# A change to a kernel

A Trainium2 kernel in Tile for eight cores. Each change is traced through the code before it is run; then its result is given, and at the end why.

## The inputs

From the reference program:

~~~python
kernel_name = 'mk_xattn_ffn_d1_seqx_r4_61f9c6'
~~~

The reference program's inputs, by name, type and shape, before any split over the cores:

~~~text
x: bfloat16 [4, 1024, 256]
ctx_1024: bfloat16 [4, 77, 256]
L0_xattn_Wq: bfloat16 [256, 256]
L0_xattn_bq: bfloat16 [256]
L0_xattn_Wk: bfloat16 [256, 256]
L0_xattn_bk: bfloat16 [256]
L0_xattn_Wv: bfloat16 [256, 256]
L0_xattn_bv: bfloat16 [256]
L0_xattn_Wo: bfloat16 [256, 256]
L0_xattn_bo: bfloat16 [256]
L0_ffn_w_fc: bfloat16 [1024, 256]
L0_ffn_b_fc: bfloat16 [1024]
L0_ffn_w_proj: bfloat16 [256, 1024]
L0_ffn_b_proj: bfloat16 [256]
~~~

## The kernel

This version passes the check below.

~~~python
import numpy as np
import ml_dtypes
from concourse import mybir
from concourse.libnrt import PhysicalAddress, get_dma_mask_from_physical, logical_to_physical_core_id
from concourse.kernels.custom_comms.operand import DstId, remote_transfer
DT = mybir.dt
ALU = mybir.AluOpType
ACTF = mybir.ActivationFunctionType
AX = mybir.AxisListType
BF, F16, F32, I32 = DT.bfloat16, DT.float16, DT.float32, DT.int32
GROUPS = [list(range(8))]
NK = 77
GH = [6, 6, 4]
GOFF = [0, 512, 1024]
NT = 11
def tile_info():
    info = []
    for j in range(NT):
        g = min(j // 4, 2)
        c = j * 128 - GOFF[g]
        h0 = sum(GH[:g]) + c // NK
        info.append((g, c, min(h0, 13)))
    return info
INFO = tile_info()
def constants():
    p = np.arange(128)
    cb = np.zeros((128, 7, 160), np.float32)
    cb[p, 0, p] = 1.0
    cb[p, 1, 28 + p % 4] = -1.0
    cb[p, 1, 60 + p % 4] = -1.0
    cb[p, 2, 4 + p // 32] = -1.0
    cb[p, 2, 36 + p // 32] = -1.0
    cb[3, 3, :] = 1.0
    cb[4, 4, 64] = 1.0
    cb[5, 5, 64] = 1.0
    cb[2, 6, :] = 1.0
    ch = np.zeros((128, 176), np.float32)
    ch[p, p] = 1.0
    for j, (g, c, hb) in enumerate(INFO):
        f = c + p
        head = np.where(f < GH[g] * NK, sum(GH[:g]) + f // NK, -1)
        for i in range(3):
            ch[:, 128 + 3 * j + i] = head == hb + i
    for hl in range(6):
        ch[:96, 161 + hl] = p[:96] // 16 == hl
    kr = np.zeros((32, 1408), np.float32)
    for g in range(3):
        for hl in range(GH[g]):
            kr[sum(GH[:g]) + hl, GOFF[g] + hl * NK:GOFF[g] + (hl + 1) * NK] = 1.0
    cb = cb.astype(ml_dtypes.bfloat16)
    cc = np.concatenate([cb[:, 0, 0:128], ch.astype(np.float16).view(ml_dtypes.bfloat16)], axis=1)
    return cb[:, 1:7], cc, kr.astype(np.float16)
def input_shard_spec():
    eight = ("core_a", "core_b", "hbm")
    return {
        "x": (("core_a", "core_b"), "hbm", None),
        "ctx_1024": (("core_a", "core_b"), None, None),
        "L0_ffn_w_fc": (eight, None),
        "L0_ffn_b_fc": (eight,),
        "L0_ffn_w_proj": (None, eight),
    }
class Event:
    def __init__(self):
        self.time = None
TUNE = {}
class Thread:
    def __init__(self, gen, prio, ready):
        args = {k: v for k, v in gen.gi_frame.f_locals.items() if isinstance(v, (int, str))}
        self.key = gen.__name__ + "".join(" %s=%s" % kv for kv in sorted(args.items()))
        self.picks = 0
        prio += TUNE.get(self.key, 0)
        self.gen, self.prio, self.ready, self.last = gen, prio, ready, None
        self.req, self.value, self.done = None, None, Event()
class Planner:
    HOP = 180
    SAME = 130
    BIAS = 250
    NEAR = 150
    def __init__(self, banks):
        self.free = {e: 0 for e in ("PE", "DVE", "ACT", "POOL", "SP")}
        self.banks = banks
        self.at = [0] * len(banks)
        self.threads = []
        self.idle = None
    def spawn(self, gen, prio=0, ready=0):
        th = Thread(gen, prio, ready)
        self.threads.append(th)
        self.step(th)
        return th.done
    def step(self, th):
        while True:
            try:
                req = th.gen.send(th.value)
            except StopIteration:
                th.done.time = th.ready
                self.threads.remove(th)
                return
            th.value = None
            if req[0] == "pick":
                th.value = TUNE.get("%s#%d" % (th.key, th.picks), req[1])
                th.picks += 1
            elif req[0] == "free":
                self.at[req[1][1]] = th.ready
            elif req[0] == "set":
                req[1].time = th.ready
            elif req[0] == "delay":
                th.ready += req[1]
            elif req[0] == "at":
                th.ready = max(th.ready, req[1])
            elif req[0] == "spawn":
                th.value = [self.spawn(g, req[1], th.ready) for g in req[2]]
            else:
                th.req = req
                return
    def candidate(self, th):
        kind = th.req[0]
        if kind == "wait":
            if any(e.time is None for e in th.req[1:]):
                return None
            return max([th.ready] + [e.time for e in th.req[1:]])
        if kind == "bank":
            times = [t for t in self.at if t is not None]
            return max(th.ready, min(times)) if times else None
        if kind == "any":
            return self.choose(th)[3]
        return self.start(th, kind)
    def choose(self, th):
        only = TUNE.get("%s#%d" % (th.key, th.picks))
        opts = [(self.start(th, e), e, c) for e, c in th.req[1].items() if only in (None, e)]
        return min((t + c + (self.BIAS if e == "DVE" else 0), e, c, t) for t, e, c in opts)
    def start(self, th, eng):
        lat = 0
        if th.last is not None and not (th.last == eng == "PE"):
            lat = self.SAME if th.last == eng else self.HOP
        return max(th.ready + lat, self.free[eng])
    def run(self):
        while self.threads:
            groups = {}
            for th in self.threads:
                t = self.candidate(th)
                if t is not None:
                    kind = th.req[0]
                    if kind == "any":
                        kind = self.choose(th)[1]
                    groups.setdefault(kind, []).append((t, th.prio, th))
            assert groups, "planner stuck"
            kind = min(groups, key=lambda g: min(c[0] for c in groups[g]))
            first = min(c[0] for c in groups[kind])
            t, _, th = min((c for c in groups[kind] if c[0] <= first + self.NEAR), key=lambda c: (c[1], c[0]))
            kind = th.req[0]
            if kind == "wait":
                th.ready, th.last = t, "X"
            elif kind == "bank":
                k = min((v, i) for i, v in enumerate(self.at) if v is not None)[1]
                self.at[k] = None
                th.ready = t
                th.value = (self.banks[k], k)
            else:
                cost = th.req[1]
                if kind == "any":
                    _, kind, cost, t = self.choose(th)
                    th.value = kind
                    th.picks += 1
                if kind == "PE" and self.idle is not None:
                    self.idle(t - self.free[kind])
                th.ready = t + cost
                self.free[kind] = th.ready
                th.last = kind
            self.step(th)
def kernel(tc, ins, outs):
    nc = tc.nc
    cbn, chn, krn = constants()
    cbd = nc.inline_tensor(cbn, name="cbd")
    chd = nc.inline_tensor(chn, name="chd")
    krd = nc.inline_tensor(krn, name="krd")
    with (
        tc.sbuf_pool(name="const", bufs=1) as cp,
        tc.psum_pool(name="banks", bufs=1) as pp,
        tc.manual_schedule(),
    ):
        body(tc, ins, outs[0], cp, pp, cbd, chd, krd)
def PRIO(stage, i=0):
    base = {"norm": -100, "bcol": -95, "Wq": -90, "Wk": -90, "ctx": -85, "query": -80, "key": -70, "max": 0, "exp": 0,
            "maxg": 3, "table": 22, "weights": 15, "Wv": 5, "Wo": 6, "value": 2, "corr": 30, "attend": 1, "ffn": 40}
    step = {"norm": 6, "query": 8, "key": 1}
    return base[stage] + step.get(stage, 10) * i
def body(tc, ins, out, cp, pp, cbd, chd, krd):
    nc = tc.nc
    V, S, P, T, Y = nc.vector, nc.scalar, nc.gpsimd, nc.tensor, nc.sync
    banks = [pp.tile([128, 512], F32, name="bank%d" % i)[:] for i in range(8)]
    pl = Planner(banks[:7])
    ENG = {"DVE": nc.vector, "ACT": nc.scalar, "POOL": nc.gpsimd}
    def copy(e, out_, in_):
        (S.copy if e == "ACT" else ENG[e].tensor_copy)(out_, in_)
    warm = cp.tile([128, 512], BF, name="warm")
    V.memset(warm[:], 0.0)
    def idle(gap):
        for _ in range(int((gap - 150) // 260)):
            T.matmul(banks[7][:, 0:256], warm[:, 0:128], warm[:, 0:256], start=True, stop=True)
    def bc(ap2, k):
        return ap2.unsqueeze(2).to_broadcast([ap2.shape[0], ap2.shape[1], k])
    def vw(bank, dt, n):
        ap = bank[0]
        if dt != F32:
            ap = ap.bitcast(dt)
        return ap[:, 0:n]
    def tile(shape, dt, name):
        return cp.tile(shape, dt, name=name)
    cb = tile([128, 6, 160], BF, "cb")
    cc = tile([128, 304], BF, "cc")
    xt = [tile([128, 2, 256], BF, "xt%d" % h) for h in range(2)]
    ctxn = tile([NK, 256], BF, "ctxn")
    wraw = tile([128, 512], BF, "wraw")
    wnat = {nm: tile([128, 2, 256], BF, "nat" + nm) for nm in ("Wk", "Wq", "Wv", "Wo")}
    browA = tile([128, 288], BF, "browA")
    browB = tile([128, 256], BF, "browB")
    browC = tile([128, 256], BF, "browC")
    kb = tile([128, 1408], F16, "kb")
    def wload(eng, nm):
        eng.dma_start(out=wnat[nm][:], in_=ins["L0_xattn_" + nm][:, :].rearrange("(m p) k -> p m k", p=128))
    def bload(eng, br, i, key, n):
        eng.dma_start(out=br[i:i + 1, 0:n], in_=ins[key][:].unsqueeze(0))
    V.memset(browA[:], 0.0)
    V.memset(browB[:], 0.0)
    V.memset(browC[:], 0.0)
    xv = ins["x"][:, :, :].rearrange("b (p t) d -> p (b t) d", t=4)
    Y.dma_start(out=xt[0][:], in_=xv[:, 0:2, :])
    S.dma_start(out=xt[1][:], in_=xv[:, 2:4, :])
    P.dma_start(out=ctxn[:], in_=ins["ctx_1024"][:, :, :].rearrange("b s d -> (b s) d"))
    Y.dma_start(out=cc[:], in_=chd[:, :])
    wload(Y, "Wk")
    wload(Y, "Wq")
    bload(P, browA, 0, "L0_xattn_bk", 256)
    bload(P, browA, 1, "L0_xattn_bq", 256)
    Y.dma_start(out=kb[96:128, :], in_=krd[:, :])
    Y.dma_start(out=wraw[:, 0:256], in_=ins["L0_ffn_w_fc"][:, :])
    Y.dma_start(out=wraw[:, 256:512].rearrange("p (m k) -> p m k", m=2),
                in_=ins["L0_ffn_w_proj"][:, :].rearrange("(m p) k -> p m k", p=128))
    wload(Y, "Wv")
    Y.dma_start(out=cb[:], in_=cbd[:, :, :])
    bload(Y, browB, 2, "L0_xattn_bv", 256)
    bload(Y, browB, 3, "L0_xattn_bo", 256)
    wload(Y, "Wo")
    bload(Y, browC, 5, "L0_ffn_b_fc", 128)
    bload(Y, browC, 4, "L0_ffn_b_proj", 256)
    idb = cc[:, 0:128]
    ch = cc[:, 128:304].bitcast(F16)
    idh = ch[:, 0:128]
    vm = ch[:, 128:161].rearrange("p (j i) -> p j i", i=3)
    mk = ch[0:96, 161:167]
    wqT = tile([128, 2, 3, 128], BF, "wqT")
    V.memset(wqT[:], 0.0)
    sel0 = tile([128, 80], BF, "sel0")
    V.memset(sel0[:], 0.0)
    V.memset(sel0[0:1, :], 1.0)
    bcol = tile([128, 3], F32, "bcol")
    V.memset(bcol[:], 0.0)
    nhalf = tile([128, 4], F32, "nhalf")
    V.memset(nhalf[:], -0.5)
    V.memset(kb[0:96, :], 0.0)
    nmx = tile([128, 4, 128], F16, "nmx")
    V.memset(nmx[:], 0.0)
    nmx = [nmx[:, t, :] for t in range(4)]
    call = tile([128, 8, 128], BF, "call")
    cx = [call[:, t, :] for t in range(4)]
    chid = [call[:, 4 + t, :] for t in range(4)]
    cw = tile([128, 64], BF, "cw")
    vb0 = tile([128, 16, 17], F16, "vb0")
    for _ in range(7):
        T.matmul(banks[7], warm[:, 0:128], warm[:], start=True, stop=True)
    pl.free.update(PE=3300, DVE=2500, ACT=2700, POOL=2700, SP=7000)
    pl.idle = idle
    ev = {}
    def E(*key):
        return ev.setdefault(key, Event())
    def pow2c(amax, n, c, name, c0=0, width=64):
        e2 = tile([128, n], I32, name)
        yield ("DVE", 78)
        V.tensor_scalar(e2[:], amax.bitcast(I32), 0x7F800000, None, ALU.bitwise_and)
        e = yield ("any", {"DVE": 85, "POOL": 175 + 6.6 * n})
        ENG[e].tensor_scalar(c[:, 0:64].rearrange("p (r b) -> p r b", r=2)[:, :, c0:c0 + n],
                             e2[:].bitcast(F32).unsqueeze(1).to_broadcast([128, 2, n]), 2.0 ** -126, 24.0, ALU.max, ALU.mult)
    xnT = [tile([128, 2, 128], F16, "xnT%d" % t) for t in range(4)]
    qt = tile([128, 3, 512], F16, "qt")
    def norm1(t):
        yield ("at", 2550 + 400 * (t // 2))
        x = xt[t // 2][:, t % 2, :]
        st = tile([128, 6], F32, "l1st%d" % t)
        mv = tile([128, 2], F32, "l1mv%d" % t)
        rs = tile([128, 1], F32, "l1rs%d" % t)
        yield ("DVE", 331)
        V.bn_stats(st[:], x)
        yield ("DVE", 75)
        V.bn_aggr(mv[:], st[:])
        yield ("DVE", 69)
        V.tensor_scalar(rs[:], mv[:, 1:2], 1e-5, None, ALU.add)
        yield ("POOL", 505)
        P.tensor_tensor(rs[:], rs[:], nhalf[:, 0:1], ALU.pow)
        xn = tile([128, 256], F16, "xn%d" % t)
        yield ("DVE", 256)
        V.tensor_scalar(xn[:], x, mv[:, 0:1], rs[:], ALU.subtract, ALU.mult)
        b = yield ("bank",)
        ps = vw(b, F16, 256).rearrange("p (k r) -> p k r", k=2)
        yield ("PE", 130)
        for k in range(2):
            T.transpose(ps[:, k, :], xn[:, k * 128:(k + 1) * 128], idh)
        e = yield ("any", {"ACT": 264, "DVE": 198})
        copy(e, xnT[t][:], ps[:])
        yield ("free", b)
        yield ("set", E("xn", t))
    wT = {}
    def wtrans(nm, at):
        yield ("at", at)
        b = yield ("bank",)
        ps = vw(b, BF, 512).rearrange("p (k n) -> p k n", k=2)
        yield ("PE", 430 if nm in ("Wk", "Wq") else 260)
        for m in range(2):
            for k in range(2):
                T.transpose(ps[:, k, m * 128:(m + 1) * 128], wnat[nm][:, m, k * 128:(k + 1) * 128], idb)
        if nm == "Wq":
            e = yield ("any", {"ACT": 530, "DVE": 410})
            copy(e, wqT[:, :, 0:2, 0:96], ps[:, :, 0:192].rearrange("p k (g c) -> p k g c", g=2))
            copy(e, wqT[:, :, 2, 0:64], ps[:, :, 192:256])
        else:
            w = tile([128, 2, 256], BF, "T" + nm)
            e = yield ("any", {"ACT": 478, "DVE": 335})
            copy(e, w[:], ps[:])
            wT[nm] = w
        yield ("free", b)
        yield ("set", E(nm))
    ctxT = tile([128, 2, 256], BF, "ctxT")
    def ctxtr():
        yield ("at", 3350)
        b = yield ("bank",)
        ps = vw(b, BF, 2 * (NK + 1)).rearrange("p (k n) -> p k n", k=2)
        yield ("PE", 150)
        for k in range(2):
            T.transpose(ps[:, k, 0:NK], ctxn[:, k * 128:(k + 1) * 128], idb[0:NK, 0:NK])
        e = yield ("any", {"DVE": 370, "ACT": 520})
        for k in range(2):
            copy(e, ctxT[:, k, 0:3 * NK].rearrange("p (r n) -> p r n", r=3), ps[:, k, 0:NK].unsqueeze(1).to_broadcast([128, 3, NK]))
        yield ("free", b)
        yield ("set", E("ctx"))
    def bcols():
        yield ("at", 4300)
        b = yield ("bank",)
        ps = vw(b, F32, 18).rearrange("p (g i) -> p g i", g=3)[0:96]
        yield ("PE", 30)
        for g in range(3):
            T.matmul(ps[:, g, :], browA[:, 96 * g:96 * g + 96], idb[:, 0:6], start=True, stop=True)
        yield ("DVE", 70)
        V.tensor_scalar(bcol[0:96, 0:3], ps[:, :, 1], 0.25, None, ALU.mult)
        yield ("free", b)
        yield ("set", E("bcol"))
    def keys(g):
        yield ("at", 4300)
        yield ("wait", E("Wk"), E("ctx"))
        m = GH[g] * 16
        b = yield ("bank",)
        ps = vw(b, F32, NK)
        yield ("PE", 130)
        for k in range(2):
            T.matmul(ps[0:m, :], wT["Wk"][:, k, 96 * g:96 * g + m], ctxT[:, k, 0:NK], start=k == 0, stop=False)
        T.matmul(ps[0:m, :], browA[:, 96 * g:96 * g + m], sel0[:, 0:NK], start=False, stop=True)
        yield ("DVE", 65 + GH[g] * 81)
        V.tensor_tensor(kb[0:m, GOFF[g]:GOFF[g] + GH[g] * NK].rearrange("p (h k) -> p h k", k=NK),
                             ps[0:m, :].unsqueeze(1).to_broadcast([m, GH[g], NK]), bc(mk[0:m, 0:GH[g]], NK), ALU.mult)
        yield ("free", b)
        yield ("set", E("k", g))
    UNITS = [(0, 1), (1, 2), (2, 4)]
    def query(u, g):
        t0, t1 = UNITS[u]
        yield ("wait", E("Wq"), E("bcol"), *[E("xn", t) for t in range(t0, t1)])
        w = 128 * (t1 - t0)
        b = yield ("bank",)
        ps = vw(b, F32, w)
        yield ("PE", 1.05 * w)
        for t in range(t0, t1):
            for k in range(2):
                T.matmul(ps[:, 128 * (t - t0):128 * (t - t0) + 128], wqT[:, k, g, :], xnT[t][:, k, :], start=k == 0, stop=k == 1)
        e = yield ("any", {"ACT": 145 + 0.833 * w, "DVE": 130 + w})
        if e == "ACT":
            S.activation(qt[:, g, 128 * t0:128 * t1], ps, ACTF.Identity, bias=bcol[:, g:g + 1], scale=0.25)
        else:
            V.tensor_scalar(qt[:, g, 128 * t0:128 * t1], ps, 0.25, bcol[:, g:g + 1], ALU.mult, ALU.add)
        yield ("free", b)
        for t in range(t0, t1):
            yield ("set", E("q", t, g))
    def maxima(t):
        yield ("wait", *[E("max", t, g) for g in range(3)])
        b = yield ("bank",)
        ps = vw(b, F16, 128)
        yield ("PE", 60)
        T.transpose(ps, nmx[t], idh)
        e = yield ("any", {"DVE": 265, "ACT": 370})
        copy(e, qt[96:128, :, t * 128:(t + 1) * 128], ps[96:128, :].unsqueeze(1).to_broadcast([32, 3, 128]))
        yield ("free", b)
        yield ("set", E("m", t))
    def maxg(t, g):
        yield ("wait", E("q", t, g), E("k", g))
        n = GH[g] * NK
        b = yield ("bank",)
        ps = vw(b, F32, n)
        yield ("PE", n * 0.52)
        T.matmul(ps, qt[:, g, t * 128:(t + 1) * 128], kb[:, GOFF[g]:GOFF[g] + n], start=True, stop=True)
        yield ("DVE", 65 + n * 1.04)
        V.tensor_reduce(nmx[t][:, 96 + 6 * g:96 + 6 * g + GH[g]], ps.rearrange("p (h k) -> p h k", k=NK), AX.X, ALU.max, negate=True)
        yield ("free", b)
        yield ("set", E("max", t, g))
    pt = tile([128, NT, 512], F16, "pt")
    def exps(t):
        yield ("wait", E("m", t))
        done = yield ("spawn", PRIO("exp", t), [expq(t, j0) for j0 in range(0, NT, 4)])
        yield ("wait", *done)
        yield ("set", E("e", t))
    def expq(t, j0):
        n = min(4, NT - j0)
        b = yield ("bank",)
        ps = b[0].rearrange("p (j r) -> p j r", j=4)
        yield ("PE", 70 * n)
        for j in range(j0, j0 + n):
            T.matmul(ps[:, j - j0, :], kb[:, 128 * j:128 * j + 128], qt[:, INFO[j][0], 128 * t:128 * t + 128], start=True, stop=True)
        yield ("ACT", 50 + 107 * n)
        S.activation(pt[:, j0:j0 + n, 128 * t:128 * t + 128], ps[:, 0:n, :], ACTF.Exp)
        yield ("free", b)
    def table():
        yield ("wait", *[E("e", t) for t in range(4)])
        yield ("ACT", 1400)
        S.activation(warm[0:1, 510:511], warm[0:1, 511:512], ACTF.Gelu)
        yield ("set", E("table"))
    mine = tile([128, 640], BF, "mine")
    every = tile([128, 8, 640], BF, "every")
    def weights():
        yield ("at", 5300)
        wam = tile([128, 16], F32, "wam")
        yield ("DVE", 602)
        V.tensor_reduce(wam[:], wraw[:].rearrange("p (b k) -> p b k", k=32), AX.X, ALU.max, apply_absolute_value=True)
        yield from pow2c(wam[:], 16, cw, "ew")
        wc = cw[:, 0:16]
        wy = tile([128, 512], BF, "wy")
        wz = tile([128, 512], BF, "wz")
        yield ("POOL", 1000)
        P.tensor_tensor(wy[:].rearrange("p (b k) -> p b k", k=32), wraw[:].rearrange("p (b k) -> p b k", k=32), bc(wc, 32), ALU.add)
        yield ("POOL", 1330)
        P.tensor_tensor(wz[:, 0:256].rearrange("p (b k) -> p b k", k=32), wy[:, 0:256].rearrange("p (b k) -> p b k", k=32),
                        bc(wc[:, 0:8], 32), ALU.subtract)
        for m in range(2):
            P.tensor_tensor(wz[:, 256 + 128 * m:384 + 128 * m].rearrange("p (k b) -> p b k", b=4),
                            wy[:, 256 + 128 * m:384 + 128 * m].rearrange("p (b k) -> p b k", k=32),
                            bc(wc[:, 8 + 4 * m:12 + 4 * m], 32), ALU.subtract)
        b = yield ("bank",)
        ps = vw(b, BF, 512)
        yield ("PE", 260)
        for i in range(4):
            T.transpose(ps[:, i * 128:(i + 1) * 128], wz[:, i * 128:(i + 1) * 128], idb)
        yield ("ACT", 528)
        S.copy(mine[:, 0:256], ps[:, 0:256])
        S.copy(mine[:, 384:640], ps[:, 256:512])
        yield ("free", b)
        yield ("at", 7800)
        b = yield ("bank",)
        ps = vw(b, F32, 128)
        yield ("PE", 200)
        for k in range(2):
            T.matmul(ps, cb[:, 1, 4 - 4 * k:132 - 4 * k], mine[:, 128 * k:128 * k + 128], start=k == 0, stop=False)
        T.matmul(ps, cb[:, 4, 0:128], browC[:, 0:128], start=False, stop=True)
        yield ("ACT", 158)
        S.copy(mine[:, 256:384], ps)
        yield ("DVE", 202)
        V.tensor_tensor(mine[32:64, 256:384], ps[32:64, :], mine[32:64, 256:384], ALU.subtract)
        yield ("free", b)
        yield ("wait", E("entered"))
        yield ("POOL", 150)
        cc = group[1]
        cc.remote_dma_broadcast_einops(every[:], mine[:], remote_sem=cc.sems[0], repeat="R P f -> S P R f")
        cc.wait_inc(cc.sems[0], 16, acquire=[every[:]])
        yield ("delay", 4100)
        yield ("set", E("every"))
    vb = tile([128, NT, 3, 17], F16, "vb")
    def values():
        yield ("at", 6000)
        yield ("POOL", 100)
        group.append(tc.collective(replica_groups=GROUPS, shared_outs=[every[:]] + [r[:] for r in recv], sems=7))
        group.append(group[0].__enter__())
        yield ("set", E("entered"))
        yield ("POOL", 410)
        P.memset(vb0[:], 0.0)
        P.tensor_copy(vb[:, :, :, 16], vm)
        yield ("POOL", 920)
        P.memset(call[:], 0.0)
        P.memset(call[:, :, 64:65], 1.0)
        yield ("wait", E("Wv"), E("ctx"))
        done = yield ("spawn", PRIO("value"), [value(j0, n) for j0, n in ((0, 6), (6, 5))])
        yield ("wait", done[0])
        yield ("POOL", 166)
        P.tensor_copy(vb0[:, 0:3, :], vb[:, 0, :, :])
        yield ("wait", *done)
        yield ("set", E("vb"))
    def value(j0, n):
        b = yield ("bank",)
        ps = vw(b, F32, 288).rearrange("p (j i d) -> p j i d", j=6, i=3)
        yield ("PE", 75 * n)
        for j in range(j0, j0 + n):
            g, c, hb = INFO[j]
            for k in range(2):
                T.matmul(ps[:, j - j0, :, :], ctxT[:, k, c % NK:c % NK + 128], wT["Wv"][:, k, hb * 16:hb * 16 + 48], start=k == 0, stop=False)
            T.matmul(ps[:, j - j0, :, :], cb[:, 5, 0:128], browB[:, hb * 16:hb * 16 + 48], start=False, stop=True)
        yield ("DVE", 370)
        V.tensor_tensor(vb[:, j0:j0 + n, :, 0:16].rearrange("p j i d -> p (j i) d"), ps[:, 0:n].rearrange("p j i d -> p (j i) d"),
                        bc(vm[:, j0:j0 + n, :].rearrange("p j i -> p (j i)"), 16), ALU.mult)
        yield ("free", b)
    sp = tile([128, 256], BF, "sp")
    def corr():
        yield ("wait", E("every"))
        b = yield ("bank",)
        ps = vw(b, F32, 256)
        for k0 in (0, 2, 4, 6):
            yield ("PE", 263)
            for k in (k0, k0 + 1):
                T.matmul(ps, cb[:, 0, 28 - 4 * k:156 - 4 * k], every[:, k, 384:640], start=k == 0, stop=False)
        yield ("PE", 132)
        T.matmul(ps, cb[:, 3, 0:128], browC[:], start=False, stop=True)
        yield ("ACT", 264)
        S.copy(sp[:], ps)
        yield ("DVE", 335)
        V.tensor_tensor(sp[32:64, :], ps[32:64, :], sp[32:64, :], ALU.subtract)
        yield ("free", b)
        yield ("set", E("sp"))
    x1 = [tile([128, 256], F32, "x1%d" % t) for t in range(4)]
    xqT = [tile([128, 3, 128], BF, "xqT%d" % t) for t in range(4)]
    def attend(t):
        def wt(shape, dt, nm):
            return tile(shape, dt, "%s%d" % (nm, t))
        yield ("wait", E("e", t), E("vb"), E("Wo"))
        b = yield ("bank",)
        ps = vw(b, F32, 272).rearrange("p (h d) -> p h d", d=17)
        yield ("PE", 420)
        T.matmul(ps, pt[:, 0, t * 128:(t + 1) * 128], vb0[:], start=True, stop=True)
        for j in range(1, NT):
            hb = INFO[j][2]
            T.matmul(ps[:, hb:hb + 3, :], pt[:, j, t * 128:(t + 1) * 128], vb[:, j, :, :],
                     start=False, stop=True, skip_group_check=True)
        rd = wt([128, 16], F32, "rd")
        yield ("DVE", 165)
        V.reciprocal(rd[:], ps[:, :, 16])
        at = wt([128, 16, 16], F16, "at")
        yield ("DVE", 335)
        V.tensor_tensor(at[:], ps[:, :, 0:16], bc(rd[:], 16), ALU.mult)
        yield ("free", b)
        b = yield ("bank",)
        ps2 = vw(b, F16, 256).rearrange("p (k r) -> p k r", k=2)
        yield ("PE", 132)
        for k in range(2):
            T.transpose(ps2[:, k, :], at[:, 8 * k:8 * k + 8, :].rearrange("p h d -> p (h d)"), idh)
        atT = wt([128, 2, 128], F16, "atT")
        e = yield ("any", {"DVE": 198, "ACT": 264})
        copy(e, atT[:], ps2)
        yield ("free", b)
        b = yield ("bank",)
        ps3 = vw(b, F32, 256)
        yield ("PE", 525)
        T.matmul(ps3, idb, xt[t // 2][:, t % 2, :], start=True, stop=False)
        T.matmul(ps3, cb[:, 2, 0:128], browB[:], start=False, stop=False)
        for k in range(2):
            T.matmul(ps3, atT[:, k, :], wT["Wo"][:, k, :], start=False, stop=k == 1)
        st2 = wt([128, 6], F32, "st2")
        mv2 = wt([128, 2], F32, "mv2")
        rs2 = wt([128, 1], F32, "rs2")
        (kept,) = yield ("spawn", PRIO("attend", t), [keep(t, ps3)])
        yield ("DVE", 331)
        V.bn_stats(st2[:], ps3)
        yield ("spawn", 0, [release(b, kept)])
        yield ("DVE", 75)
        V.bn_aggr(mv2[:], st2[:])
        yield ("DVE", 69)
        V.tensor_scalar(rs2[:], mv2[:, 1:2], 1e-5, None, ALU.add)
        yield ("POOL", 505)
        P.tensor_tensor(rs2[:], rs2[:], nhalf[:, 0:1], ALU.pow)
        xn2 = wt([128, 256], F32, "xn2")
        nm2 = wt([128, 1], F32, "nm2")
        e = yield ("pick", "DVE" if t < 2 else "ACT")
        if e == "DVE":
            yield ("DVE", 323)
            V.tensor_scalar(xn2[:], x1[t][:], mv2[:, 0:1], rs2[:], ALU.subtract, ALU.mult)
        else:
            yield ("DVE", 130)
            V.tensor_scalar(nm2[:], mv2[:, 0:1], rs2[:], -1.0, ALU.mult, ALU.mult)
            yield ("ACT", 493)
            S.activation(xn2[:], x1[t][:], ACTF.Identity, bias=nm2[:], scale=rs2[:])
        xam = wt([128, 8], F32, "xam")
        yield ("DVE", 335)
        V.tensor_reduce(xam[:], xn2[:].rearrange("p (b k) -> p b k", k=32), AX.X, ALU.max, apply_absolute_value=True)
        yield from pow2c(xam[:], 8, cx[t], "ex%d" % t)
        xy = wt([128, 256], BF, "xy")
        e = yield ("any", {"DVE": 335, "POOL": 567})
        ENG[e].tensor_tensor(xy[:].rearrange("p (b k) -> p b k", k=32), xn2[:].rearrange("p (b k) -> p b k", k=32), bc(cx[t][:, 0:8], 32), ALU.add)
        b = yield ("bank",)
        ps4 = vw(b, BF, 384).rearrange("p (k r) -> p k r", k=3)
        yield ("PE", 198)
        T.transpose(ps4[:, 2, :], cx[t], idb)
        for k in range(2):
            T.transpose(ps4[:, k, :], xy[:, k * 128:(k + 1) * 128], idb)
        e = yield ("any", {"DVE": 265, "ACT": 370})
        copy(e, xqT[t][:], ps4)
        yield ("free", b)
        yield ("set", E("xq", t))
    def release(b, kept):
        yield ("wait", kept)
        yield ("free", b)
    def keep(t, ps3):
        e = yield ("any", {"ACT": 264, "DVE": 335})
        copy(e, x1[t][:], ps3)
    ov = out[:, :, :].rearrange("b (h p t) d -> p (b h) (t d)", h=2, t=4)
    def ffn(t):
        yield ("wait", E("xq", t), E("every"), E("table"))
        h = tile([128, 8, 32, 4], F16, "h%d" % t)
        hq = tile([128, 9, 128], BF, "hq%d" % t)
        hy = tile([128, 8, 32, 4], BF, "hy%d" % t)
        ham = tile([128, 32], F32, "ham%d" % t)
        halves = yield ("spawn", PRIO("ffn", t), [hidden(t, n, h, hq, hy, ham) for n in range(2)])
        yield ("wait", halves[0])
        b = yield ("bank",)
        po = vw(b, F32, 256)
        yield ("PE", 525)
        for k in range(4):
            T.matmul(po, hq[:, k, :], every[:, k, 384:640], start=k == 0, stop=False)
        yield ("wait", halves[1], E("sp"))
        yield ("PE", 660)
        for k in range(4, 8):
            T.matmul(po, hq[:, k, :], every[:, k, 384:640], start=False, stop=False)
        T.matmul(po, hq[:, 8, :], sp[:], start=False, stop=True)
        outb = tile([128, 256], BF, "outb%d" % t)
        yield ("DVE", 335)
        V.tensor_tensor(outb[:], po, x1[t][:], ALU.add)
        yield ("free", b)
        yield ("POOL", 200)
        sent.append(t)
        deliver(t, outb, len(sent))
        if len(sent) == 4:
            group[0].__exit__(None, None, None)
    recv = [tile([128, 8, 256], BF, "recv%d" % t) for t in range(4)]
    group = []
    sent = []
    def deliver(t, outb, nth):
        cc = group[1]
        parts = [(1, 4), (4, 6), (6, 8)] if nth == 4 else [(1, 8)]
        sems = cc.sems[nth:nth + len(parts)]
        for arm in tc.SwitchCoreId([mybir.EngineType.Pool, mybir.EngineType.SP], n=256):
            rank = arm.logical % 8
            src = int(arm) % 128
            dst = logical_to_physical_core_id(arm.logical - rank, arm.node_id_4, trn_type="TRN2")
            if rank:
                pa = PhysicalAddress.from_phys(dst, node_id=arm.node_id_4)
                sem = next(m for m, (a, z) in zip(sems, parts) if a <= rank < z)
                cc.remote_dma_fused([remote_transfer(
                    dst_ids=[DstId(rid=pa.rid, pnc=pa.pnc)], dma_engine_mask=get_dma_mask_from_physical(src, dst),
                    remote_sem=sem.sem, src=outb[:], dst=recv[t][:, rank, :])])
            else:
                Y.dma_start(out=ov[:, 0, t * 256:(t + 1) * 256], in_=outb[:])
                for m, (a, z) in zip(sems, parts):
                    members = [logical_to_physical_core_id(arm.logical + r, arm.node_id_4, trn_type="TRN2") for r in range(a, z)]
                    cc.wait_inc(m, sum(bin(get_dma_mask_from_physical(x, src)).count("1") for x in members), acquire=[recv[t][:, a:z, :]])
                    Y.dma_start(out=ov[:, a:z, t * 256:(t + 1) * 256], in_=recv[t][:, a:z, :])
    def hidden(t, n, h, hq, hy, ham):
        cs = slice(4 * n, 4 * n + 4)
        c = chid[t]
        b = yield ("bank",)
        ph = vw(b, F32, 512)
        yield ("PE", 790)
        for k in range(3):
            T.matmul(ph, xqT[t][:, k, :], every[:, cs, k * 128:(k + 1) * 128], start=k == 0, stop=k == 2)
        yield ("ACT", 478)
        S.activation(h[:, cs].rearrange("p c k b -> p c b k"), ph.rearrange("p (c b k) -> p c b k", b=4, k=32), ACTF.Gelu)
        yield ("free", b)
        yield ("DVE", 602)
        src = h[:, cs]
        V.tensor_reduce(ham[:, 16 * n:16 * n + 16].rearrange("p (c b) -> p c b", b=4), src.rearrange("p c k b -> p c b k"),
                        AX.X, ALU.max, apply_absolute_value=True)
        yield from pow2c(ham[:, 16 * n:16 * n + 16], 16, c, "eh%d%d" % (t, n), 16 * n)
        yield ("set", E("c", t, n))
        e = yield ("any", {"DVE": 335, "POOL": 1105})
        ENG[e].tensor_tensor(hy[:, cs], h[:, cs], c[:, 16 * n:16 * n + 16].rearrange("p (c b) -> p c b", b=4).unsqueeze(2).to_broadcast([128, 4, 32, 4]), ALU.add)
        if n == 1:
            yield ("wait", E("c", t, 0))
        parts = [(0, 2), (2, 4 + n)] if (t, n) == (3, 1) else [(0, 4 + n)]
        done = yield ("spawn", PRIO("ffn", t), [turn(t, n, a, z, hq, hy, c) for a, z in parts])
        yield ("wait", *done)
    def turn(t, n, a, z, hq, hy, c):
        b = yield ("bank",)
        pq = vw(b, BF, 640)
        yield ("PE", 66 * (z - a))
        for k in range(a, z):
            T.transpose(pq[:, 128 * k:128 * k + 128], hy[:, 4 * n + k].rearrange("p k b -> p (k b)") if k < 4 else c, idb)
        w = 128 * (z - a)
        e = yield ("any", {"ACT": 50 + 0.833 * w, "DVE": 65 + 0.52 * w})
        copy(e, hq[:, 4 * n + a:4 * n + z, :], pq[:, 128 * a:128 * z].rearrange("p (c k) -> p c k", k=128))
        yield ("free", b)
    for t in range(4):
        pl.spawn(norm1(t), PRIO("norm", t))
    pl.spawn(ctxtr(), PRIO("ctx"))
    pl.spawn(bcols(), PRIO("bcol"))
    pl.spawn(wtrans("Wk", 3500), PRIO("Wk"))
    pl.spawn(wtrans("Wq", 3900), PRIO("Wq"))
    for g in range(3):
        pl.spawn(keys(g), PRIO("key", g))
    for u in range(len(UNITS)):
        for g in range(3):
            pl.spawn(query(u, g), PRIO("query", u))
    for t in range(4):
        for g in range(3):
            pl.spawn(maxg(t, g), PRIO("maxg", t))
        pl.spawn(maxima(t), PRIO("max", t))
        pl.spawn(exps(t), PRIO("exp", t))
    pl.spawn(table(), PRIO("table"))
    pl.spawn(weights(), PRIO("weights"))
    pl.spawn(wtrans("Wv", 7000), PRIO("Wv"))
    pl.spawn(wtrans("Wo", 7400), PRIO("Wo"))
    pl.spawn(values(), PRIO("value"))
    pl.spawn(corr(), PRIO("corr"))
    for t in range(4):
        pl.spawn(attend(t), PRIO("attend", t))
        pl.spawn(ffn(t), PRIO("ffn", t))
    pl.run()
~~~

## The check

Each version is built for the chip and then run in the instruction-level simulator with its race detector on. The run must end, and the outputs must be finite and agree with the reference within bounds. A version can fail by a data race, a semaphore race, a deadlock, NaN or inf, wrong values, a read of memory that it has not written, or a refusal by the build. The simulator fills memory that was never written with NaN and refuses most reads of bytes that still belong to an earlier tile. Tile gives a tile its slot at its first write; tiles of one tag take their slots in the order in which the code first writes them, while other ready work may be reordered; a deadlock over slots is found when the kernel is built.

## Change 1, to the kernel above

~~~diff
--- before.py
+++ after.py
@@ -62,7 +62,39 @@
 class Event:
     def __init__(self):
         self.time = None
-TUNE = {}
+TUNE = {
+    "attend t=0": -245, "attend t=0#0": "ACT", "attend t=0#1": "ACT", "attend t=0#3": "POOL", "attend t=0#4": "DVE",
+    "attend t=1": -233, "attend t=1#0": "ACT", "attend t=1#2": "POOL", "attend t=1#3": "POOL", "attend t=1#4": "ACT",
+    "attend t=2": -51, "attend t=2#1": "DVE", "attend t=2#2": "DVE", "attend t=2#3": "POOL", "attend t=2#4": "ACT",
+    "attend t=3": -557, "attend t=3#0": "DVE", "attend t=3#1": "ACT", "attend t=3#2": "DVE", "attend t=3#3": "POOL",
+    "attend t=3#4": "ACT", "corr": -39, "ctxtr": -135, "ctxtr#0": "ACT", "expq j0=0 t=0": -10, "expq j0=0 t=1": 28,
+    "expq j0=0 t=3": -155, "expq j0=4 t=0": -244, "expq j0=4 t=1": -46, "expq j0=4 t=2": 30, "expq j0=4 t=3": -2,
+    "expq j0=8 t=0": 8, "expq j0=8 t=1": 593, "expq j0=8 t=2": -47, "expq j0=8 t=3": 11, "exps t=0": -20,
+    "exps t=2": -65, "exps t=3": 61, "ffn t=0": 72, "ffn t=1": 48, "ffn t=2": 22, "ffn t=3": -23,
+    "hidden n=0 t=0": -237, "hidden n=0 t=0#0": "DVE", "hidden n=0 t=0#1": "POOL", "hidden n=0 t=1": 408,
+    "hidden n=0 t=1#1": "POOL", "hidden n=0 t=2": -3, "hidden n=0 t=2#0": "POOL", "hidden n=0 t=2#1": "POOL",
+    "hidden n=0 t=3": -108, "hidden n=0 t=3#0": "POOL", "hidden n=0 t=3#1": "DVE", "hidden n=1 t=0": -98,
+    "hidden n=1 t=0#0": "DVE", "hidden n=1 t=0#1": "DVE", "hidden n=1 t=1": 465, "hidden n=1 t=1#0": "DVE",
+    "hidden n=1 t=2#0": "POOL", "hidden n=1 t=3": -571, "hidden n=1 t=3#0": "POOL", "hidden n=1 t=3#1": "POOL",
+    "keep t=0": 5, "keep t=1": 27, "keep t=1#0": "ACT", "keep t=2": -43, "keep t=2#0": "DVE", "keep t=3": 340,
+    "keys g=0": 64, "keys g=1": 57, "keys g=2": 8, "maxg g=0 t=0": 1, "maxg g=0 t=1": -211, "maxg g=0 t=2": 312,
+    "maxg g=0 t=3": 339, "maxg g=1 t=0": -10, "maxg g=1 t=1": 242, "maxg g=1 t=2": 83, "maxg g=1 t=3": 604,
+    "maxg g=2 t=0": -108, "maxg g=2 t=1": 43, "maxg g=2 t=2": -27, "maxg g=2 t=3": 6, "maxima t=0": 7,
+    "maxima t=0#0": "ACT", "maxima t=1": -574, "maxima t=1#0": "ACT", "maxima t=2": 4, "maxima t=3#0": "ACT",
+    "norm1 t=0": 1, "norm1 t=0#0": "ACT", "norm1 t=1": 170, "norm1 t=2": -11, "norm1 t=2#0": "ACT", "norm1 t=3": 24,
+    "norm1 t=3#0": "ACT", "query g=0 u=1": -63, "query g=0 u=1#0": "DVE", "query g=0 u=2": 61, "query g=1 u=0": -50,
+    "query g=1 u=1": 173, "query g=1 u=1#0": "ACT", "query g=1 u=2": -8, "query g=1 u=2#0": "ACT",
+    "query g=2 u=0": -125, "query g=2 u=1": 194, "query g=2 u=1#0": "ACT", "query g=2 u=2": 305,
+    "query g=2 u=2#0": "ACT", "release": -5, "table": -51, "turn a=0 n=0 t=0 z=4": -65,
+    "turn a=0 n=0 t=0 z=4#0": "ACT", "turn a=0 n=0 t=1 z=4": 373, "turn a=0 n=0 t=1 z=4#0": "ACT",
+    "turn a=0 n=0 t=2 z=4": 30, "turn a=0 n=0 t=2 z=4#0": "ACT", "turn a=0 n=0 t=3 z=4": 6,
+    "turn a=0 n=1 t=0 z=5": 27, "turn a=0 n=1 t=1 z=5": -77, "turn a=0 n=1 t=1 z=5#0": "DVE",
+    "turn a=0 n=1 t=2 z=5": -11, "turn a=0 n=1 t=2 z=5#0": "DVE", "turn a=0 n=1 t=3 z=2": 217,
+    "turn a=0 n=1 t=3 z=2#0": "ACT", "turn a=2 n=1 t=3 z=5": 26, "value j0=0 n=6": 372, "value j0=6 n=5": 422,
+    "values": 53, "weights": 61, "weights#0": "POOL", "wtrans at=3500 nm=Wk": 18, "wtrans at=3500 nm=Wk#0": "ACT",
+    "wtrans at=7000 nm=Wv": 1, "wtrans at=7000 nm=Wv#0": "ACT", "wtrans at=7400 nm=Wo": 189,
+    "wtrans at=7400 nm=Wo#0": "ACT",
+}
 class Thread:
     def __init__(self, gen, prio, ready):
         args = {k: v for k, v in gen.gi_frame.f_locals.items() if isinstance(v, (int, str))}
@@ -578,6 +610,7 @@
         P.tensor_tensor(rs2[:], rs2[:], nhalf[:, 0:1], ALU.pow)
         xn2 = wt([128, 256], F32, "xn2")
         nm2 = wt([128, 1], F32, "nm2")
+        yield ("wait", kept)
         e = yield ("pick", "DVE" if t < 2 else "ACT")
         if e == "DVE":
             yield ("DVE", 323)
~~~

### Trace

1. Hunks in order.
 - Hunk 1 replaces `TUNE = {}` with a table of integers (added to thread priorities) and engine names (read by `pick` and `choose`). It names no tile, bank, semaphore or shape. It can change the order in which instructions are emitted, the PSUM bank index each thread draws, the engine of each "any" step, the number of `idle` matmuls, and the order of `deliver` calls.
 - Hunk 2 adds `yield ("wait", kept)` in `attend`, after `rs2`'s power and before `xn2`. It touches the planner event of `keep(t, ps3)`, which writes `x1[t]`.

2. Key format. `Thread` builds the key from the generator's name and its sorted int and str locals. `expq(t, j0)` gives "expq j0=0 t=0", `turn` gives "turn a=0 n=0 t=0 z=4", and `wtrans` gives "wtrans at=3500 nm=Wk". `release(b, kept)` has a tuple and an Event, so its key is "release". A key that matched nothing would only leave a default in place.

3. Could a forced engine be missing from the options, so that `min` gets an empty sequence in `choose`? The picks of `attend` are:
 - #0: the `atT` copy {DVE, ACT}
 - #1: the explicit "pick"
 - #2: inside `pow2c` {DVE, POOL}
 - #3: `xy` {DVE, POOL}
 - #4: the `ps4` copy {DVE, ACT}

 The table gives t=0 ACT, ACT, -, POOL, DVE; t=1 ACT, -, POOL, POOL, ACT; t=2 -, DVE, DVE, POOL, ACT; t=3 DVE, ACT, DVE, POOL, ACT. All are members. In `hidden`, #0 is `pow2c` and #1 is `hy`, both {DVE, POOL}, and the table uses only those. `weights#0` is POOL in `pow2c`. `keep`, `maxima`, `norm1`, `query`, `ctxtr`, `wtrans` and `turn` get ACT or DVE, which they offer. No lookup fails.

4. Does a forced POOL step touch PSUM, which the Trainium skill's PSUM page forbids? `pow2c` reads `e2` and writes `c`, `xy` reads `xn2` and `cx[t]`, and `hy` reads `h` and `c`. All come from `cp.tile`, in SBUF. The steps that read `ps` banks offer only ACT and DVE. Legal.

5. The other arm of "pick". t=0 now takes ACT: `nm2 = mv2[:,0]*rs2*-1`, then Identity with `bias=nm2`, `scale=rs2`, which is (x1-mean)*rs. `nm2` is written on DVE immediately before. t=2 takes DVE and never writes `nm2`, nor does it read it. The values agree up to rounding.

6. Hunk 2. Without a wait, could `xn2` be emitted before `copy(e, x1[t][:], ps3)`? `keep` is a separate thread, and "keep t=3": 340 pushes it late. Tile derives dependencies from the order of the code, so a read emitted before the write would find unwritten bytes. `(kept,) = yield ("spawn", ...)` binds the Event, and `candidate` returns None while its time is None. `done.time` is set only at StopIteration, after `copy` has been emitted. So `x1[t]` always comes first. `ffn`'s `x1[t]` read follows `E("xq", t)`, later still.

7. Can that new wait stick? `keep` needs only ACT or DVE and holds no bank; `release` waits for the same Event and then frees. `bn_stats` is emitted before `release` is spawned, so the bank is not handed on ahead of that read. It closes.

8. Can the planner run out of its 7 banks? A thread that holds a bank across a wait on another thread is `ffn` (`po`, waiting for `halves[1]` and `sp`), at most 4 of them. `attend`'s `ps3` waits only for `keep`. Three banks remain for `corr`, `hidden` and `turn`, none of which waits for an Event while holding one. With any priorities `assert groups` holds.

9. With arbitrary priorities, does every cross-thread read have an Event? Places tried:
 - `qt` rows 96..127: `query` writes all 128 partitions, `maxg` waits on "q" and "k", `maxima` waits on all three "max" before overwriting, `expq` runs after "m". For t=3, each `query u=2` writes its g's columns 256..511 before its own "q",3 is set, so it cannot overwrite the maxima later.
 - `kb`: keys write rows 0..95; `expq` runs after "m", and "m" implies every "k". The tail columns 1332..1407 are zeroed at the top and rows 96..127 are loaded by DMA.
 - `call`: `P.memset(call[:], 0.0)` is in `values`, and `cx`/`chid` writes come after "vb" in `attend` or after "xq" in `ffn`. The memset precedes them even with "values": 53 and "attend t=3": -557.
 - `chid[t]`: the n=1 turn transposes all of `c`, including n=0's columns; `yield ("wait", E("c", t, 0))` guards it. This matters since "hidden n=1 t=3" has -571 against -108.
 - `vb`, `vb0`: "vb" is set after both `value` threads and the `vb0` copy; `done[0]` is j0=0, whose `vb[:, 0]` is what is copied.
 - `ctxT`, `wT["Wv"]`, `wT["Wo"]`, `wT["Wk"]`: each reader waits on its event. Largest slice end is below 77+128=205, inside 231 written columns.
 - `hq`: all four slices 0..3 precede `po` through `halves[0]`; slices 4..8 through `halves[1]`; `sp` through "sp".
 - `every`: `corr` and `ffn` wait on "every", set after `cc.wait_inc`.
 - `pt`: `exps` waits for its three `expq`.

 None is left open.

10. Bank contents. Different groups interleave on PE, e.g. `corr` yields between pairs of matmuls. Could another `start=True` clear its bits? `at[k] = None` holds the bank until "free", so no other thread writes there; `idle` uses only `banks[7]`, outside `banks[:7]`. The zero region is one bank, per the Trainium skill's PSUM page. Engine conflicts on one bank get Tile's ordering, since every access is through that bank's tile.

11. Does reordering make a cyclic wait between engines? Each engine's queue follows the one emission order, and every dependency points to an earlier emission, so within a core no cycle can form. Across cores, the broadcast is emitted ahead of its `wait_inc`, and its source `mine` depends only on earlier code. All eight cores share the same order.

12. `deliver` order. If t=3 or t=1 goes first, `nth` comes from `len(sent)`, so the semaphores are `cc.sems[1]`, `[2]`, `[3]`, then `[4:7]`: seven in all with `sems[0]`, each used by one delivery. `recv[t]` and the output columns are keyed by t, and the parts by rank. Sender and receiver use the same `nth`. `__exit__` comes at the fourth, whatever its t. `cc` exists because "every" implies "entered".

13. Idle count and table. `idle` reads `warm[:, 0:256]`; the Gelu preload writes only column 510. More or fewer idle matmuls change nothing. Extra ACT copies stay on functions the table loads cover.

14. Weighing. The priorities move emission, but each cross-thread read has an Event, or its thread is spawned after the write is emitted. The riskiest access is the `x1[t]` read in `xn2` with `keep` delayed, and `yield ("wait", kept)` closes it. Forecast: the version passes.

Verdict before the run: it passes the check (chance of passing: 92 in 100).

### Result

The version passed the check.

## Why change 1 passed

A near version read memory that it had not written, or went out of bounds:

~~~text
concourse.bass_interp.WorkerFailure: Worker process crashed during simulation: 5 (exit code 1), 6 (exit code 1), 7 (exit code 1)
Worker 5 raised RuntimeError: Attempt to read data for sbuf tensor x10_180 (id: 40) accessed memory that's uninitialized
(The other workers' errors are in this exception's `raised`, and on stderr.)
~~~

From that version to this one:

~~~diff
--- before.py
+++ after.py
@@ -64,36 +64,35 @@
         self.time = None
 TUNE = {
-    "attend t=0#0": "ACT", "attend t=0#2": "POOL", "attend t=0#3": "POOL", "attend t=0#4": "ACT", "attend t=1": -26,
-    "attend t=1#0": "ACT", "attend t=1#1": "DVE", "attend t=1#3": "POOL", "attend t=1#4": "DVE", "attend t=2": -58,
-    "attend t=2#0": "ACT", "attend t=2#2": "POOL", "attend t=2#3": "DVE", "attend t=2#4": "ACT", "attend t=3": -1637,
-    "attend t=3#2": "DVE", "attend t=3#3": "POOL", "attend t=3#4": "ACT", "bcols": 56, "corr": 4, "ctxtr": -14,
-    "ctxtr#0": "ACT", "expq j0=0 t=0": -2, "expq j0=0 t=1": -38, "expq j0=0 t=2": 335, "expq j0=0 t=3": 8,
-    "expq j0=4 t=1": -102, "expq j0=4 t=2": 55, "expq j0=4 t=3": 994, "expq j0=8 t=0": 15, "expq j0=8 t=1": 7,
-    "expq j0=8 t=2": -25, "expq j0=8 t=3": -21, "exps t=0": 8, "exps t=1": 342, "exps t=2": -75, "exps t=3": 137,
-    "ffn t=0": 34, "ffn t=1": 43, "ffn t=2": -1, "ffn t=3": 349, "hidden n=0 t=0": -2, "hidden n=0 t=0#1": "POOL",
-    "hidden n=0 t=1": 2, "hidden n=0 t=1#0": "DVE", "hidden n=0 t=1#1": "POOL", "hidden n=0 t=2": -140,
-    "hidden n=0 t=2#0": "POOL", "hidden n=0 t=2#1": "POOL", "hidden n=0 t=3": 53, "hidden n=0 t=3#0": "DVE",
-    "hidden n=0 t=3#1": "POOL", "hidden n=1 t=0": -2, "hidden n=1 t=0#0": "POOL", "hidden n=1 t=0#1": "DVE",
-    "hidden n=1 t=1": 63, "hidden n=1 t=1#0": "POOL", "hidden n=1 t=1#1": "DVE", "hidden n=1 t=2": -50,
-    "hidden n=1 t=2#0": "DVE", "hidden n=1 t=2#1": "POOL", "hidden n=1 t=3": 182, "hidden n=1 t=3#0": "POOL",
-    "keep t=0": 1002, "keep t=0#0": "DVE", "keep t=1": 4, "keep t=1#0": "ACT", "keep t=2": -116, "keep t=2#0": "DVE",
-    "keep t=3": -7, "keep t=3#0": "ACT", "keys g=0": 9, "keys g=1": -4, "keys g=2": 15, "maxg g=0 t=0": -16,
-    "maxg g=0 t=1": -69, "maxg g=0 t=2": -65, "maxg g=0 t=3": -16, "maxg g=1 t=1": 392, "maxg g=1 t=2": -1576,
-    "maxg g=1 t=3": 52, "maxg g=2 t=0": -36, "maxg g=2 t=1": 998, "maxg g=2 t=2": 311, "maxg g=2 t=3": 185,
-    "maxima t=0": 41, "maxima t=0#0": "ACT", "maxima t=1": 17, "maxima t=1#0": "DVE", "maxima t=2": 52,
-    "maxima t=2#0": "DVE", "maxima t=3": 43, "maxima t=3#0": "ACT", "norm1 t=0": 25, "norm1 t=0#0": "ACT",
-    "norm1 t=1": 61, "norm1 t=2": 45, "norm1 t=2#0": "ACT", "norm1 t=3": 39, "query g=0 u=0": 43,
-    "query g=0 u=1": 368, "query g=0 u=2": 159, "query g=0 u=2#0": "ACT", "query g=1 u=0": -1633, "query g=1 u=1": 51,
-    "query g=1 u=1#0": "ACT", "query g=1 u=2": 703, "query g=1 u=2#0": "ACT", "query g=2 u=0": 117,
-    "query g=2 u=0#0": "ACT", "query g=2 u=1": 414, "query g=2 u=1#0": "ACT", "query g=2 u=2": -115,
-    "query g=2 u=2#0": "ACT", "release": 162, "table": 18, "turn a=0 n=0 t=0 z=4": -50,
-    "turn a=0 n=0 t=0 z=4#0": "ACT", "turn a=0 n=0 t=1 z=4": -70, "turn a=0 n=0 t=2 z=4": -9,
-    "turn a=0 n=0 t=2 z=4#0": "ACT", "turn a=0 n=0 t=3 z=4": -129, "turn a=0 n=0 t=3 z=4#0": "ACT",
-    "turn a=0 n=1 t=0 z=5#0": "ACT", "turn a=0 n=1 t=1 z=5": -61, "turn a=0 n=1 t=1 z=5#0": "DVE",
-    "turn a=0 n=1 t=2 z=5": -20, "turn a=0 n=1 t=2 z=5#0": "ACT", "turn a=0 n=1 t=3 z=2": 120,
-    "turn a=2 n=1 t=3 z=5": 53, "turn a=2 n=1 t=3 z=5#0": "DVE", "value j0=0 n=6": -11, "value j0=6 n=5": 197,
-    "values": -42, "weights": 157, "weights#0": "POOL", "wtrans at=3500 nm=Wk": -4, "wtrans at=3500 nm=Wk#0": "ACT",
-    "wtrans at=3900 nm=Wq": -17, "wtrans at=3900 nm=Wq#0": "ACT", "wtrans at=7000 nm=Wv": 53,
-    "wtrans at=7000 nm=Wv#0": "ACT", "wtrans at=7400 nm=Wo": -11, "wtrans at=7400 nm=Wo#0": "ACT",
+    "attend t=0": -245, "attend t=0#0": "ACT", "attend t=0#1": "ACT", "attend t=0#3": "POOL", "attend t=0#4": "DVE",
+    "attend t=1": -233, "attend t=1#0": "ACT", "attend t=1#2": "POOL", "attend t=1#3": "POOL", "attend t=1#4": "ACT",
+    "attend t=2": -51, "attend t=2#1": "DVE", "attend t=2#2": "DVE", "attend t=2#3": "POOL", "attend t=2#4": "ACT",
+    "attend t=3": -557, "attend t=3#0": "DVE", "attend t=3#1": "ACT", "attend t=3#2": "DVE", "attend t=3#3": "POOL",
+    "attend t=3#4": "ACT", "corr": -39, "ctxtr": -135, "ctxtr#0": "ACT", "expq j0=0 t=0": -10, "expq j0=0 t=1": 28,
+    "expq j0=0 t=3": -155, "expq j0=4 t=0": -244, "expq j0=4 t=1": -46, "expq j0=4 t=2": 30, "expq j0=4 t=3": -2,
+    "expq j0=8 t=0": 8, "expq j0=8 t=1": 593, "expq j0=8 t=2": -47, "expq j0=8 t=3": 11, "exps t=0": -20,
+    "exps t=2": -65, "exps t=3": 61, "ffn t=0": 72, "ffn t=1": 48, "ffn t=2": 22, "ffn t=3": -23,
+    "hidden n=0 t=0": -237, "hidden n=0 t=0#0": "DVE", "hidden n=0 t=0#1": "POOL", "hidden n=0 t=1": 408,
+    "hidden n=0 t=1#1": "POOL", "hidden n=0 t=2": -3, "hidden n=0 t=2#0": "POOL", "hidden n=0 t=2#1": "POOL",
+    "hidden n=0 t=3": -108, "hidden n=0 t=3#0": "POOL", "hidden n=0 t=3#1": "DVE", "hidden n=1 t=0": -98,
+    "hidden n=1 t=0#0": "DVE", "hidden n=1 t=0#1": "DVE", "hidden n=1 t=1": 465, "hidden n=1 t=1#0": "DVE",
+    "hidden n=1 t=2#0": "POOL", "hidden n=1 t=3": -571, "hidden n=1 t=3#0": "POOL", "hidden n=1 t=3#1": "POOL",
+    "keep t=0": 5, "keep t=1": 27, "keep t=1#0": "ACT", "keep t=2": -43, "keep t=2#0": "DVE", "keep t=3": 340,
+    "keys g=0": 64, "keys g=1": 57, "keys g=2": 8, "maxg g=0 t=0": 1, "maxg g=0 t=1": -211, "maxg g=0 t=2": 312,
+    "maxg g=0 t=3": 339, "maxg g=1 t=0": -10, "maxg g=1 t=1": 242, "maxg g=1 t=2": 83, "maxg g=1 t=3": 604,
+    "maxg g=2 t=0": -108, "maxg g=2 t=1": 43, "maxg g=2 t=2": -27, "maxg g=2 t=3": 6, "maxima t=0": 7,
+    "maxima t=0#0": "ACT", "maxima t=1": -574, "maxima t=1#0": "ACT", "maxima t=2": 4, "maxima t=3#0": "ACT",
+    "norm1 t=0": 1, "norm1 t=0#0": "ACT", "norm1 t=1": 170, "norm1 t=2": -11, "norm1 t=2#0": "ACT", "norm1 t=3": 24,
+    "norm1 t=3#0": "ACT", "query g=0 u=1": -63, "query g=0 u=1#0": "DVE", "query g=0 u=2": 61, "query g=1 u=0": -50,
+    "query g=1 u=1": 173, "query g=1 u=1#0": "ACT", "query g=1 u=2": -8, "query g=1 u=2#0": "ACT",
+    "query g=2 u=0": -125, "query g=2 u=1": 194, "query g=2 u=1#0": "ACT", "query g=2 u=2": 305,
+    "query g=2 u=2#0": "ACT", "release": -5, "table": -51, "turn a=0 n=0 t=0 z=4": -65,
+    "turn a=0 n=0 t=0 z=4#0": "ACT", "turn a=0 n=0 t=1 z=4": 373, "turn a=0 n=0 t=1 z=4#0": "ACT",
+    "turn a=0 n=0 t=2 z=4": 30, "turn a=0 n=0 t=2 z=4#0": "ACT", "turn a=0 n=0 t=3 z=4": 6,
+    "turn a=0 n=1 t=0 z=5": 27, "turn a=0 n=1 t=1 z=5": -77, "turn a=0 n=1 t=1 z=5#0": "DVE",
+    "turn a=0 n=1 t=2 z=5": -11, "turn a=0 n=1 t=2 z=5#0": "DVE", "turn a=0 n=1 t=3 z=2": 217,
+    "turn a=0 n=1 t=3 z=2#0": "ACT", "turn a=2 n=1 t=3 z=5": 26, "value j0=0 n=6": 372, "value j0=6 n=5": 422,
+    "values": 53, "weights": 61, "weights#0": "POOL", "wtrans at=3500 nm=Wk": 18, "wtrans at=3500 nm=Wk#0": "ACT",
+    "wtrans at=7000 nm=Wv": 1, "wtrans at=7000 nm=Wv#0": "ACT", "wtrans at=7400 nm=Wo": 189,
+    "wtrans at=7400 nm=Wo#0": "ACT",
 }
 class Thread:
@@ -612,4 +611,5 @@
         xn2 = wt([128, 256], F32, "xn2")
         nm2 = wt([128, 1], F32, "nm2")
+        yield ("wait", kept)
         e = yield ("pick", "DVE" if t < 2 else "ACT")
         if e == "DVE":
~~~

`keep` is a separate planner thread that writes `x1[t]`; `attend` reads `x1[t]` for `xn2`. The rule, from the code: instructions are emitted in the order the planner resumes threads, and a read emitted before its write has nothing to depend on. So `x1[t]` is where retuned priorities could most easily break the kernel.

`yield ("wait", kept)` settles it. `candidate` returns None while `kept.time` is None, and that time is set only at StopIteration, after `copy(e, x1[t][:], ps3)` has been emitted. Every value in `TUNE` therefore keeps the write first.

The near version lacks that line, and its whole table differs too; it has `"keep t=0": 1002` with `"keep t=0#0": "DVE"`. Its message, an uninitialized read of `x10_180`, fits `"x1%d" % t` at t=0. The message names only the tensor, but the code leaves one pair: `x1[0]` is read only for `xn2` and, after `E("xq", t)`, in `ffn`, so the `xn2` `V.tensor_scalar` on DVE (the default pick for t=0) was emitted ahead of the delayed copy. `bn_stats` was not exposed there: it reads `ps3`, which its own thread wrote, and it is emitted before `release` is spawned. `release` protects the delayed copy's read of `ps3` by holding the bank until `kept`.

The first kernel also lacks the wait. With `TUNE` empty, only planner timing protected it: `keep` was ready at the spawn, while `xn2` came after 331, 75 and 69 on DVE and 505 on POOL.

On a chip. No chip run of this version is shown, and a pass in the simulator leaves that open.

The trace in hindsight. Step 6 decided it: it asked what happens if `xn2` is emitted before the copy, and closed it with `kept`. The near run shows that hazard is real, at t=0. Step 13's "Extra ACT copies stay on functions the table loads cover" quotes no line, but the Trainium skill's page "ScalarE: Activation LUTs" supports it: copy is in every table set, and the compiler back end puts a load before each activation that needs one. The passing run leaves no failure from it in the simulator. Recounted: seven semaphores, `cc.sems[0]`, three singles and `[4:7]`; `ctxT` slice end at most 76+128=204, inside 231; four `po` banks leave three of seven. The pass settles for this table the doubts over forced engines, planner stalls and delivery order.

To carry over. When a change retunes priorities in a planner whose pick order is the emission order, list every tile written in one thread and read in another, and demand an explicit event between them unless the reading thread is spawned after the write is emitted; estimated times protect only the table they were tried with.
